# A change to a kernel

A Trainium2 kernel in raw Bass. Each change is traced through the code before it is run; then its result is given, and at the end why.

## The inputs

The reference program's inputs, by name, type and shape:

~~~text
L0_attn_a_x: float32 [8, 512, 128]
L0_attn_a_Wq: float32 [128, 128]
L0_attn_a_Wk: float32 [128, 128]
L0_attn_a_Wv: float32 [128, 128]
L0_attn_a_Wo: float32 [128, 128]
L0_attn_b_W_attn: float32 [384, 128]
L0_attn_b_W_out: float32 [128, 128]
L0_ffn_Ws: float32 [128, 8]
L0_ffn_bs: float32 [8]
L0_ffn_Wg: float32 [8, 128, 344]
L0_ffn_Wu: float32 [8, 128, 344]
L0_ffn_Wd: float32 [8, 344, 128]
L1_attn_a_Wk: float32 [128, 1024]
L1_attn_a_Wv: float32 [128, 1024]
L1_attn_a_Wq: float32 [128, 1024]
L1_attn_a_Wbeta: float32 [128, 16]
L1_attn_a_Wout: float32 [1024, 128]
L1_attn_b_Wq: float32 [128, 128]
L1_attn_b_Wk: float32 [128, 128]
L1_attn_b_Wv: float32 [128, 128]
L1_attn_b_Wp: float32 [128, 128]
L1_attn_b_bp: float32 [128]
L1_attn_b_rel_embed: float32 [256, 128]
L1_ffn_gate_w: float32 [8, 128]
L1_ffn_down_w: float32 [8, 64, 128]
L1_ffn_down_b: float32 [8, 64]
L1_ffn_up_w: float32 [8, 128, 64]
L1_ffn_up_b: float32 [8, 128]
~~~

## The kernel

This version passes the check below. Parts that the changes do not touch are left out, as marked.

~~~python
from contextlib import ExitStack
import concourse.bass as bass
from concourse import mybir
F32 = mybir.dt.float32
BF16 = mybir.dt.bfloat16
ACT = mybir.ActivationFunctionType
ALU = mybir.AluOpType
AX = mybir.AxisListType
P = 128
T = 512
NT = T // P
H = 16
HD = P // H
# ... lines 14 to 22 left out
G4 = 4
NG = H // G4
BLOCKS = [(0, 0), (0, 1), (0, 2), (0, 3), (1, 1), (1, 2), (1, 3), (3, 3), (2, 2), (2, 3)]
SLOT = {b: n for n, b in enumerate(BLOCKS)}
COLS = len(BLOCKS) * P
JOBS = [[0], [1, 3], [2]]
JOB_AT = [0, 512, 1024]
JOB_N = [512, 512, 256]
LAYERS = ["attn_a", "moe_1", "attn_b", "moe_2", "lin_attn", "adapter_1", "rel_attn", "adapter_2"]
def build(nc, a_x, a_wq, a_wk, a_wv, a_wo, b_wattn, b_wout, m_ws, m_bs, m_wg, m_wu, m_wd,
# ... lines 33 to 41 left out
    with ExitStack() as ctx:
        def sb(name, shape, dt=F32):
            return ctx.enter_context(nc.sbuf_tensor(name, shape, dt))
        def sem(name):
            return ctx.enter_context(nc.semaphore(name))
        ident = sb("ident", [P, P])
        identb = sb("identb", [P, P], BF16)
        mask_qk = sb("mask_qk", [P, P], BF16)
        mask_kq = sb("mask_kq", [P, P], BF16)
# ... lines 51 to 53 left out
        spread_q = sb("spread_q", [P, 3, H // 2, 2, 8, HD], BF16)
        spread_k = sb("spread_k", [P, 3, H // 2, 2, 8, HD], BF16)
        pick_max = sb("pick_max", [P, G4, P], BF16)
        head_of = sb("head_of", [P, H])
        pair_of = sb("pair_of", [P, 2])
        before = sb("before", [P, E, E])
# ... lines 60 to 62 left out
        relT = sb("relT", [P, 2, 3 * P], BF16)
# ... lines 64 to 90 left out
        def part(at, shape, dt=F32):
            n = 1
            for d in shape:
                n *= d
            words = n if dt == F32 else (n + 1) // 2
            assert at + words <= WORK, (at + words, WORK)
            ap = work[:, at:at + words]
            if dt != F32:
                ap = ap.bitcast(dt)
            if len(shape) > 1:
                names = "abcd"[:len(shape)]
                ap = ap.rearrange("p (" + " ".join(names) + ") -> p " + " ".join(names),
                                  **dict(zip(names[1:], shape[1:])))
            return ap, at + words
        NSTAGE = 3 + 1 + 4 + 2 + KD + KD
        stage, at = part(0, [NSTAGE, P])
        stage_gate, at = part(at, [P])
        q_st, at = part(0, [H // 2, T], BF16)
        k_st, at = part(at, [H // 2, T], BF16)
        ring_at = at
        res, at = part(ring_at, [2, T])
        k_parts, at = part(at, [3, T], BF16)
        q_parts, at = part(ring_at + 3072, [3, T + 2], BF16)
        qk_part = lambda w, n: (q_parts[:, n, 1:T + 1], k_parts[:, n, :])[w]
        prob, at = part(at, [2, COLS])
        neg_max, at = part(at, [2, NT, G4])
        max_res, at = part(at, [2, NT, G4])
# ... lines 118 to 124 stand in the diff
        sc, at = part(at2, [H, len(BLOCKS), P])
        r_neg_max, at = part(at, [2, NT])
        r_rden, at = part(at, [2, NT, G4])
        silu, at = part(0, [2, T])
        hidden, at = part(at, [2, NF, T])
        lg, at = part(at, [NT, E])
        gt, at = part(at, [NT, E, E])
        eq, at = part(at, [NT, E, E])
        rank, at = part(at, [NT, E])
        top, at = part(at, [NT])
        lgd, at = part(at, [NT, E])
        ex, at = part(at, [NT, E])
        mix, at = part(at, [NT, E])
        tot, at = part(at, [NT])
        l_qT, at = part(0, [NC2, T])
        l_kT, at = part(at, [NC2, T])
        l_k, at = part(at, [NT, H * DM])
        l_v, at = part(at, [NT, H * DM])
        l_vk, at = part(at, [NT, H * DM])
        l_sq, at = part(at, [2, T])
        l_sqk, at = part(at, [2, 512])
        l_wt, at = part(at, [2, 2, NT, P])
        l_st, at = part(at, [2, NT - 1, P])
        l_tmp, at = part(at, [2, NT, P])
        l_beta, at = part(at, [NT, H])
        l_ssum, at = part(at, [2, NT, H])
        l_rec, at = part(at, [2, NT, H])
        l_inv, at = part(at, [2, NT, H])
        pooled, at = part(0, [1])
        pool_rep, at = part(at, [P])
        d_hid, at = part(at, [KD, T])
        d_up, at = part(at, [KD, P])
        d_lg, at = part(at, [E])
        d_negm, at = part(at, [1])
        d_ex, at = part(at, [E])
        d_z, at = part(at, [1])
        d_p, at = part(at, [E])
        d_gt, at = part(at, [E, E])
        d_eq, at = part(at, [E, E])
        d_rank, at = part(at, [E])
        d_w, at = part(at, [E])
        d_s, at = part(at, [1])
        d_w4, at = part(at, [KD])
        d_wT, at = part(at, [P])
        psum = ctx.enter_context(nc.psum_tensor("banks", [P, 8, 512], F32))
        def bank(n):
            return psum[:, n, :]
# ... lines 172 to 188 left out
        a_hi = sem("attn_part_hi")
        a_res = sem("attn_part_rest")
        a_mid = sem("attn_part_mid")
        a_lo = sem("attn_part_lo")
        a_v = sem("attn_values")
        a_spread = sem("attn_spread")
        a_qst = sem("attn_q_stacked")
        a_kst = sem("attn_k_stacked")
# ... lines 197 to 204 left out
        a_cols = sem("attn_group_columns")
        a_rows = sem("attn_group_rows")
        a_o = sem("attn_heads_out")
        a_oT = sem("attn_out_transposed")
# ... lines 209 to 217 stand in the diff
        r_sum = sem("rel_scores_summed")
        r_sT = sem("rel_scores_transposed")
        r_max = sem("rel_row_max")
        r_p = sem("rel_probabilities")
        r_pT = sem("rel_prob_transposed")
        r_pTa = sem("rel_prob_columns_act")
        r_pTv = sem("rel_prob_columns_vec")
# ... lines 225 to 299 left out
        def _(sp):
            with nc.allow_non_contiguous_dma(reason="biases by partition"):
                for dst, src in loads:
                    sp.dma_start(dst, src).then_inc(loaded, 16)
# ... lines 304 to 311 left out
        def pool_norm(eng, n):
            eng.wait_ge(normed, 8 * n + 8)
            eng.tensor_scalar(rstd[:, :], moments[:, :, 1], EPS, None, ALU.add).then_inc(pool_step, 1)
            eng.wait_ge(pool_step, n + 1)
            eng.tensor_tensor(rstd[:, :], rstd[:, :], half[:, 0:1].to_broadcast([P, NT]),
                              ALU.pow).then_inc(rstd_ok, 1)
        def pool_split(eng, n):
# ... lines 319 to 331 stand in the diff
            for i in range(NC2):
                t, c = i // 2, i % 2
                eng.wait_ge(l_kv, i + 1)
# ... lines 335 to 337 left out
                eng.tensor_tensor(l_sqk[:, i % 2, :], k, k, ALU.mult).then_inc(l_sqks, 1)
            eng.wait_ge(l_bok, 1)
            for c in range(NC2 + 2):
                if c < NC2:
                    eng.wait_ge(l_vks, c + 1)
                    v = l_v[:, :, P * c:P * c + P].rearrange("p t (r d) -> p t r d", r=2)
                    eng.tensor_tensor(v, v, l_beta[:, :, 2 * c:2 * c + 2].unsqueeze(3)
                                      .to_broadcast([P, NT, 2, DM]), ALU.mult).then_inc(l_bv, 1)
                if c >= 2:
# ... lines 347 to 349 left out
                    eng.tensor_tensor(v, v, l_tmp[:, c % 2, :, :], ALU.add).then_inc(l_os, 1)
        @block.gpsimd
        def _(eng):
# ... lines 353 to 358 left out
            eng.memset(values[:, :, :, HD:HD + 1], 1.0).then_inc(zeroed, 1)
            eng.wait_ge(zeroed, len(zeros) + 7)
            for m in (ident, identb):
                eng.affine_select(out=m[:, :], in_=m[:, :], compare_op=ALU.not_equal, fill=1.0, base=0,
                                  pattern=[[-1, P]], channel_multiplier=1).then_inc(const, 1)
            eng.affine_select(out=mask_qk[:, :], in_=mask_qk[:, :], compare_op=ALU.is_ge, fill=MASKED, base=0,
                              pattern=[[-1, P]], channel_multiplier=1).then_inc(const, 1)
            eng.affine_select(out=mask_kq[:, :], in_=mask_kq[:, :], compare_op=ALU.is_ge, fill=MASKED, base=0,
                              pattern=[[1, P]], channel_multiplier=-1).then_inc(const, 1)
            eng.affine_select(out=keep_ge[:, :], in_=keep_ge[:, :], compare_op=ALU.is_ge, fill=0.0, base=0,
                              pattern=[[-1, P]], channel_multiplier=1).then_inc(const, 1)
            eng.affine_select(out=before[:, :, :], in_=before[:, :, :], compare_op=ALU.is_gt, fill=0.0, base=0,
                              pattern=[[1, E], [-1, E]], channel_multiplier=0).then_inc(const, 1)
            n_const = 6
            for spread, of_slot in ((spread_q, Q_PART), (spread_k, K_PART)):
                for slot, x_part in enumerate(of_slot):
                    v = spread[:, x_part, :, :, slot, :]
                    eng.affine_select(out=v, in_=v, compare_op=ALU.not_equal, fill=1.0, base=0,
                                      pattern=[[-16, H // 2], [-8, 2], [-1, HD]],
                                      channel_multiplier=1).then_inc(const, 1)
                    n_const += 1
            for p3 in range(3):
                eng.wait_ge(const, n_const)
                eng.affine_select(out=pick_max[:, :, :], in_=pick_max[:, :, :], compare_op=ALU.not_equal,
                                  fill=1.0, base=-G4 * p3, pattern=[[-1, G4], [0, P]],
                                  channel_multiplier=1).then_inc(const, 1)
                n_const += 1
            for tab, n, width in ((head_of, H, HD), (pair_of, 2, DM)):
                eng.affine_select(out=tab[:, :], in_=tab[:, :], compare_op=ALU.is_ge, fill=0.0, base=0,
                                  pattern=[[-width, n]], channel_multiplier=1).then_inc(const, 1)
                n_const += 1
                eng.wait_ge(const, n_const)
                eng.affine_select(out=tab[:, :], in_=tab[:, :], compare_op=ALU.is_gt, fill=0.0, base=width,
                                  pattern=[[width, n]], channel_multiplier=-1).then_inc(const, 1)
                n_const += 1
            assert n_const == CONSTS
            with eng.Fori(0, B) as b:
# ... lines 396 to 404 left out
                pool_norm(eng, 6)
                pool_split(eng, 2)
                pool_rel(eng)
# ... lines 408 to 431 stand in the diff
                    eng.wait_ge(a_s2, 3 * (H * n + G4 * (G - 1)))
                eng.activation(neg_maxT[0:3 * G4, G % 2, :], bank(6 + G % 2)[0:3 * G4, 0:T // 2].bitcast(BF16),
                               ACT.Copy).then_inc(a_mrow, 1)
            max_rows(0)
            for h in range(H):
                if h >= 2:
                    eng.wait_ge(a_pv, H * n + h - 1)
                for j in range(3):
                    eng.wait_ge(a_s2, 3 * (H * n + h) + j + 1)
                    eng.activation(prob[:, h % 2, JOB_AT[j]:JOB_AT[j] + JOB_N[j]],
                                   bank(3 + j)[:, 0:JOB_N[j]], ACT.Exp).then_inc(a_prob, 1)
# ... lines 443 to 448 left out
            eng.activation(xnT[:, :], bank(0), ACT.Copy).then_inc(a_oTs, 1)
# ... lines 450 to 458 left out
        def act_lin(eng):
            eng.wait_ge(l_bz, 1)
            eng.activation(l_beta[:, :, :], bank(6)[:, 0:NT * H].rearrange("p (t h) -> p t h", t=NT),
                           ACT.Exp, scale=-1.0).then_inc(l_be, 1)
            for i in range(2 * NC2):
                dst = (l_qT, l_kT)[i % 2][:, i // 2, :]
                eng.wait_ge(l_pq, i + 1)
                eng.activation(dst, bank(i % 2), ACT.Copy).then_inc(l_qk, 1)
# ... lines 467 to 473 left out
            def columns(c):
                eng.wait_ge(l_oT, c + 1)
                eng.activation(l_kT[:, c, :], bank(6 + c % 2), ACT.Copy).then_inc(l_oTs, 1)
            for c in range(NC2):
# ... lines 478 to 488 left out
                if c >= 2:
                    columns(c - 2)
            columns(NC2 - 2)
            columns(NC2 - 1)
        def act_adapter(eng, n):
# ... lines 494 to 496 left out
            for k in range(KD):
                eng.wait_ge(d_dn, KD * n + k + 1)
                eng.activation(d_hid[:, k, :], bank(k), ACT.Gelu, bias=down_b[:, k:k + 1]).then_inc(d_hs, 1)
# ... lines 500 to 511 stand in the diff
                    eng.wait_ge(r_pT, 3 * (h - 1))
                for n, (t, bk, col) in enumerate(ROW_JOBS):
                    eng.wait_ge(r_max, 4 * h + (3 if n == 1 else n + 1))
                    eng.activation(r_prob[:, h % 2, at[t]:at[t] + (t + 1) * P],
                                   bank(bk)[:, col:col + (t + 1) * P], ACT.Exp,
                                   bias=r_neg_max[:, h % 2, t:t + 1]).then_inc(r_p, 1)
            def columns(h):
                for j in range(2):
                    eng.wait_ge(r_pT, 3 * h + j + 1)
                    if h >= 2:
                        eng.wait_ge(a_pv, 2 * H + h - 1)
# ... lines 523 to 534 stand in the diff
        @block.scalar
        def _(eng):
            eng.wait_ge(weights, 6)
            with eng.Fori(0, B) as b:
                act_norm(eng, 0)
                act_attn(eng, 0, float(HD) ** -0.5)
# ... lines 541 to 543 left out
                act_attn(eng, 1, float(P) ** -0.5)
# ... lines 545 to 555 left out
                eng.wait_ge(started, b + 1)
        def pe_norm(eng, n):
            for t in range(NT):
# ... lines 559 to 565 stand in the diff
            for t in range(NT):
# ... lines 567 to 585 stand in the diff
                at = P * SLOT[(s, s)]
                m = eng.matmul(bank(bk)[row:row + HD + 1, P * s:T], values[:, s, h, :],
                               p_cols[:, h % 2, at:at + T - P * s], start=(s == 0), stop=(s == NT - 1))
            m.then_inc(a_pv, 1)
        def group_rows(eng, n, G, bk):
            eng.wait_ge(a_cols, NG * n + G + 1)
            for t in range(NT):
                m = eng.transpose(bank(bk)[:, P * t:P * t + P], xnT[:, P * t:P * t + P], ident[:, :])
            m.then_inc(a_rows, 1)
        def pe_out(eng, n, w, bias):
            eng.wait_ge(a_o, NG * (n + 1))
            for t in range(NT):
                m = eng.transpose(bank(0)[:, P * t:P * t + P], xn[:, t, :], ident[:, :])
# ... lines 599 to 604 left out
                    m = eng.matmul(bank(1)[:, P * t:P * t + P], ones[0:1, 0:P], bias, start=False, stop=True)
            m.then_inc(a_y, 1)
        def rows_of(G):
# ... lines 608 to 618 stand in the diff
                    if k == 2:
                        eng.wait_ge(a_v, n + 1)
                    if k >= 3:
                        eng.wait_ge(a_max, NROW * NG * n + k - 2)
                    for hh, t, col in rows_of(G)[i]:
                        h, N = G4 * G + hh, (t + 1) * P
                        eng.wait_ge(a_qst, H // 2 * n + h // 2 + 1)
                        eng.wait_ge(a_kst, H // 2 * n + h // 2 + 1)
                        eng.matmul(bank(k % 3)[:, col:col + N], stacked(q_st, h, slice(P * t, P * t + P)),
                                   stacked(k_st, h, slice(0, N)), start=True, stop=False)
                        m = eng.matmul(bank(k % 3)[:, col + N - P:col + N], identb[:, :], mask_qk[:, :],
                                       start=False, stop=True)
                    m.then_inc(a_s1, 1)
            def max_columns(G):
                eng.wait_ge(a_mparts, NG * n + G + 1)
                if G >= 2:
                    eng.wait_ge(a_o, NG * n + G - 1)
                for t in range(NT):
                    m = eng.transpose(bank(6 + G % 2)[0:3 * G4, P // 2 * t:P // 2 * (t + 1)].bitcast(BF16),
                                      max_part[:, G % 2, t, 0:3 * G4], identb[:, :])
                m.then_inc(a_maxT, 1)
            def score_columns(h):
                G, hh = h // G4, h % G4
                if hh == 0:
                    eng.wait_ge(a_mrow, NG * n + G + 1)
                for j in range(3):
                    if h >= 1:
                        eng.wait_ge(a_prob, 3 * (H * n + h - 1) + j + 1)
                    col = 0
                    for s in JOBS[j]:
                        N = T - P * s
                        eng.matmul(bank(3 + j)[:, col:col + N], stacked(k_st, h, slice(P * s, P * s + P)),
                                   stacked(q_st, h, slice(P * s, T)), start=True, stop=False)
                        eng.matmul(bank(3 + j)[:, col:col + P], identb[:, :], mask_kq[:, :],
                                   start=False, stop=False)
                        m = eng.matmul(bank(3 + j)[:, col:col + N], pick_max[:, hh, :],
                                       neg_maxT[:, G % 2, P * s:T], start=False, stop=True)
                        col += N
                    m.then_inc(a_s2, 1)
            def weigh(h):
# ... lines 659 to 678 stand in the diff
        def pe_moe(eng, n):
            eng.wait_ge(xnT_ok, 2 * n + 2)
            for t in range(NT):
# ... lines 682 to 793 left out
        def pe_adapter(eng, n):
# ... lines 795 to 800 left out
            eng.transpose(bank(5)[0:E, 0:P], d_w[:, :], ident[:, :]).then_inc(d_wTp, 1)
# ... lines 802 to 804 left out
            for t in range(NT):
                o = bank(4)[:, P * t:P * t + P]
                for k in range(KD):
                    eng.matmul(o, d_hid[:, k, P * t:P * t + P], d_up[:, k, :], start=(k == 0), stop=False)
# ... lines 809 to 848 stand in the diff
                    if h >= 1 and i != 2:
                        eng.wait_ge(r_p, 4 * (h - 1) + (1, 3, 3, 4)[i])
                    for s in range(t + 1):
                        m = eng.transpose(bank(bk)[:, col + P * s:col + P * s + P], sc[:, h, SLOT[(s, t)], :],
# ... lines 853 to 893 stand in the diff
        def _(eng):
            eng.wait_ge(loaded, LOADED)
            eng.wait_ge(const, CONSTS)
            for n in range(NSTAGE):
                m = eng.transpose(bank(n // 4)[:, P * (n % 4):P * (n % 4) + P], stage[:, n, :], ident[:, :])
                if n % 4 == 3 or n == NSTAGE - 1:
                    m.then_inc(stage_T, 1)
            eng.transpose(bank(6)[:, 0:E], stage_gate[0:E, :], ident[0:E, 0:E]).then_inc(stage_T, 1)
# ... lines 902 to 922 left out
        def _(eng):
# ... lines 924 to 930 left out
            def norm(n):
# ... lines 932 to 941 left out
                for t in range(NT):
                    eng.tensor_scalar(xn[:, t, :], x[:, t, :], moments[:, t, 0:1], rstd[:, t:t + 1],
                                      ALU.subtract, ALU.mult).then_inc(xn_ok, 1)
            def add_to_x(bk):
                eng.tensor_tensor(x[:, :, :], x[:, :, :], flat(bk), ALU.add).then_inc(x_done, 1)
            def parts_of_qk(n, scale):
                for w in range(2):
                    eng.wait_ge(a_hi, 2 * n + w + 1)
                    eng.scalar_tensor_tensor(out=res[:, w, :], in0=bank(w), scalar=(scale, 1.0)[w],
                                             in1=qk_part(w, 0), op0=ALU.mult,
                                             op1=ALU.subtract).then_inc(a_res, 1)
                if n == 2:
                    eng.memset(q_parts[:, 0:2, 0:1], 0.0).then_inc(r_shift, 1)
                eng.wait_ge(a_proj, 3 * n + 3)
                eng.tensor_copy(values[:, :, :, 0:HD], bank(2).rearrange("p (t h d) -> p t h d", t=NT, h=H))\
                   .then_inc(a_v, 1)
                for w in range(2):
                    eng.wait_ge(a_res, 2 * n + w + 1)
# ... lines 960 to 968 stand in the diff
                link(eng.reciprocal(inv[:, G % 2, :, :].unsqueeze(3), o[:, :, :, HD:HD + 1]))
                eng.tensor_tensor(
                    xn[:, :, HD * G4 * G:HD * G4 * (G + 1)].rearrange("p t (h d) -> p t h d", h=G4),
                    o[:, :, :, 0:HD], inv[:, G % 2, :, :].unsqueeze(3).to_broadcast([P, NT, G4, HD]),
                    ALU.mult).then_inc(a_o, 1)
            def attn(n, scale):
                parts_of_qk(n, scale)
                def row_max(G, jobs):
                    for i in jobs:
                        k = NROW * (NG * n + G) + i
                        eng.wait_ge(a_s1, k + 1)
                        job = rows_of(G)[i]
                        hh, t, _ = job[0]
                        src = bank((NROW * G + i) % 3)[:, 0:len(job) * (t + 1) * P]
                        src = src.rearrange("p (h k) -> p h k", h=len(job))
                        hs = slice(hh, hh + 2 * len(job) - 1, 2)
                        eng.tensor_reduce(neg_max[:, G % 2, t, hs], src, AX.X, ALU.max,
                                          negate=True).then_inc(a_max, 1)
                def split_max(G):
                    b = G % 2
                    eng.wait_ge(a_max, NROW * (NG * n + G + 1))
                    hi, mid, lo = (max_part[:, b, :, G4 * p:G4 * p + G4] for p in range(3))
                    link(eng.tensor_copy(hi, neg_max[:, b, :, :]))
# ... lines 992 to 1006 stand in the diff
                add_to_x(1)
            def moe(n):
# ... lines 1009 to 1011 left out
                eng.tensor_tensor(lgd[:, :, :], lg[:, :, :], top[:, :].unsqueeze(2).to_broadcast([P, NT, E]),
                                  ALU.subtract).then_inc(m_lgd, 1)
                mine = lg[:, :, :].unsqueeze(3).to_broadcast([P, NT, E, E])
                other = lg[:, :, :].unsqueeze(2).to_broadcast([P, NT, E, E])
# ... lines 1016 to 1026 left out
                eng.tensor_tensor(mix[:, :, :], mix[:, :, :], tot[:, :].unsqueeze(2).to_broadcast([P, NT, E]),
                                  ALU.mult).then_inc(m_mix, 1)
                def add(e):
                    eng.wait_ge(m_y, E * n + e + 1)
                    if e == 0:
                        eng.wait_ge(m_mix, n + 1)
                    else:
                        eng.wait_ge(m_acc, E * n + e)
                    for t in range(NT):
                        i = eng.scalar_tensor_tensor(out=x[:, t, :], in0=bank(4 + e % 2)[:, P * t:P * t + P],
                                                     scalar=mix[:, t, e:e + 1], in1=x[:, t, :],
                                                     op0=ALU.mult, op1=ALU.add)
                    i.then_inc(m_acc, 1)
                    if e == E - 1:
                        eng.wait_ge(m_acc, E * (n + 1))
                        eng.nop().then_inc(x_done, 1)
                for e in range(E):
                    for j, (_, w) in enumerate(FT):
# ... lines 1045 to 1049 left out
                        eng.tensor_tensor(hidden[0:w, e % 2, j, :], silu[0:w, i % 2, :], bank(2 + i % 2)[0:w, :],
                                          ALU.mult).then_inc(m_h, 1)
# ... lines 1052 to 1054 left out
            def lin():
# ... lines 1056 to 1058 left out
                for i in range(2 * NC2):
# ... lines 1060 to 1063 left out
                    if 1 <= i <= NC2:
                        j = i - 1
                        eng.wait_ge(l_sqks, j + 1)
                        eng.tensor_reduce(l_ssum[:, 1, j // 2, 8 * (j % 2):8 * (j % 2) + 8],
                                          l_sqk[:, j % 2, :].rearrange("p (h d) -> p h d", d=DM), AX.X,
                                          ALU.add).then_inc(l_ssk, 1)
# ... lines 1070 to 1084 left out
                def scale_values(c):
                    src = l_v[:, :, P * c:P * c + P].rearrange("p t (r d) -> p t r d", r=2)
                    dst = l_vk[:, :, P * c:P * c + P].rearrange("p t (r d) -> p t r d", r=2)
                    eng.tensor_tensor(dst, src,
                                      l_inv[:, 1, :, 2 * c:2 * c + 2].unsqueeze(3).to_broadcast([P, NT, 2, DM]),
                                      ALU.mult).then_inc(l_vks, 1)
                def mask_scores(c):
                    for r in range(2):
# ... lines 1093 to 1096 left out
                        eng.tensor_tensor(l_wt[:, c % 2, r, :, :], flat(r),
                                          keep_ge[:, :].unsqueeze(1).to_broadcast([P, NT, P]),
                                          ALU.mult).then_inc(l_wts, 1)
                def scale_out(c):
# ... lines 1101 to 1105 left out
                    eng.tensor_tensor(dst, o,
                                      l_inv[:, 0, :, 2 * c:2 * c + 2].unsqueeze(3).to_broadcast([P, NT, 2, DM]),
                                      ALU.mult).then_inc(l_ts, 1)
# ... lines 1109 to 1119 left out
            def adapter(n):
                eng.wait_ge(xnT_ok, (6, 8)[n])
                link(eng.tensor_reduce(pooled[:, 0:1], xnT[:, :], AX.X, ALU.add))
                eng.tensor_scalar(pool_rep[:, :], ones[:, :], pooled[:, 0:1], 1.0 / T, ALU.mult,
                                  ALU.mult).then_inc(d_pool, 1)
# ... lines 1125 to 1140 left out
                link(eng.tensor_scalar(d_s[:, 0:1], d_s[:, 0:1], 1e-8, None, ALU.add))
                link(eng.reciprocal(d_s[:, 0:1], d_s[:, 0:1]))
                eng.tensor_scalar(d_w[:, :], d_w[:, :], d_s[:, 0:1], None, ALU.mult).then_inc(d_ws, 1)
                eng.wait_ge(d_ws, n + 1)
                link(eng.tensor_scalar(d_w4[:, :], d_w[:, 0:E:2], pair_of[:, 0:1], None, ALU.mult))
                link(eng.scalar_tensor_tensor(out=d_w4[:, :], in0=d_w[:, 1:E:2], scalar=pair_of[:, 1:2],
                                              in1=d_w4[:, :], op0=ALU.mult, op1=ALU.add))
                for k in range(KD):
                    i = eng.tensor_scalar(d_up[:, k, :], upT[:, k, :], d_w4[:, k:k + 1], None, ALU.mult)
                i.then_inc(d_ups, 1)
                eng.wait_ge(d_y, n + 1)
# ... lines 1152 to 1191 stand in the diff
                        eng.tensor_reduce(r_neg_max[:, h % 2, t:t + 1], bank(bk)[:, col:col + (t + 1) * P], AX.X,
                                          ALU.max, negate=True).then_inc(r_max, 1)
                def column(h):
                    eng.wait_ge(r_pT, 3 * h + 3)
                    if h >= 2:
# ... lines 1197 to 1211 stand in the diff
            for n in range((NSTAGE + 3) // 4):
                eng.wait_ge(stage_T, n + 1)
            b4 = [bank(n).rearrange("p (j d) -> p j d", d=P) for n in range(8)]
            eng.tensor_copy(w_b[:, :, :], b4[0]).then_inc(weights, 1)
            eng.tensor_copy(w_r[:, :, :], b4[1]).then_inc(weights, 1)
            eng.tensor_copy(relT[:, 0, 0:2 * P], bank(2)[:, 0:2 * P]).then_inc(set_up, 1)
            eng.tensor_copy(relT[:, 0, 2 * P:3 * P], bank(2)[:, 0:P])
            eng.wait_ge(set_up, 1)
            eng.tensor_tensor(rel_res[:, :], bank(2)[:, 0:2 * P], relT[:, 0, 0:2 * P],
# ... lines 1221 to 1275 left out
~~~

## The check

Each version is built for the chip and then run in the instruction-level simulator with its race detector on. The run must end, and the outputs must be finite and agree with the reference within bounds. A version can fail by a data race, a semaphore race, a deadlock, NaN or inf, wrong values, a read of memory that it has not written, or a refusal by the build. The simulator fills memory that was never written with NaN and refuses most reads of bytes that still belong to an earlier tile. The race detector takes semaphore waits and drains, with what follows from them, as order. Queue order serves between TensorE's matmuls and transposes, except in the row-tile case below; on another engine it does not order a compute instruction's write after an earlier compute instruction's read, whatever the distance. It also counts as data races, when nothing orders them, two engines on one PSUM bank and 32-partition quadrant, reads included; two matmuls from different row tiles of one tiling mode into one bank and quadrant; and two Pool instructions in which different Q7 cores both read or both write the same 16 partitions, the cores being counted from each operand's start partition. A wait on an engine's compute instruction covers its earlier compute instructions. Most reads of SBUF or PSUM bytes last written under another tensor's name are refused, padding included.

## Change 1, to the kernel above

~~~diff
--- before.py
+++ after.py
@@ -118,7 +118,9 @@
         max_part, at = part(at, [2, NT, 4 * G4], BF16)
         rden, at = part(at, [2, NT, G4])
         IC = 16
-        q_masked, at = part(ring_at, [2, 2, IC, NT * H], BF16)
+        q_masked0, _ = part(ring_at, [2, IC, NT * H], BF16)
+        q_masked1, at = part(ring_at + 2 * T + 3 * T // 2, [2, IC, NT * H], BF16)
+        q_masked = (q_masked0, q_masked1)
         assert at <= ring_at + 3072
         r_prob, _ = part(ring_at, [2, COLS])
         r_probT, at2 = part(ring_at + 2 * COLS, [2, COLS])
@@ -209,9 +211,11 @@
         a_oTs = sem("attn_out_columns")
         a_y = sem("attn_out_projected")
         r_shift = sem("rel_q_shifted")
-        r_qm = sem("rel_q_masked")
+        r_qm = sem("rel_q_masked_vec")
+        r_qmp = sem("rel_q_masked_pool")
         r_rel_ok = sem("rel_products")
         r_even = sem("rel_even_blocks")
+        r_late = sem("rel_even_blocks_act")
         r_odd = sem("rel_odd_blocks")
         r_diag = sem("rel_diagonals")
         r_main = sem("rel_scores_qk")
@@ -319,13 +323,32 @@
             for w in range(2):
                 eng.wait_ge(a_res, 2 * n + w + 1)
                 eng.tensor_copy(qk_part(w, 1), res[:, w, :]).then_inc(a_mid, 1)
+        def mask_q(eng, c, n):
+            src = q_parts[:, n, 0:T].rearrange("p (t i) -> p i t", t=NT)[:, IC * c:IC * c + IC, :]
+            return eng.tensor_tensor(q_masked[c % 2][:, n, :, :].rearrange("p i (t h) -> p i t h", t=NT),
+                                     src.unsqueeze(3).to_broadcast([P, IC, NT, H]),
+                                     head_of[:, :].unsqueeze(1).unsqueeze(1).to_broadcast([P, IC, NT, H]),
+                                     ALU.mult)
         def pool_rel(eng):
+            def mask(c):
+                if c % 2 == 0:
+                    return
+                if c == 1:
+                    eng.wait_ge(r_shift, 1)
+                    eng.wait_ge(a_lo, 6)
+                else:
+                    eng.wait_ge(r_rel_ok, 2 * (IC // 8) * (c - 1))
+                mask_q(eng, c, 1).then_inc(r_qmp, 1)
+            mask(1)
             for c in range(P // IC):
+                if c + 2 < P // IC:
+                    mask(c + 2)
                 eng.wait_ge(r_even, IC // 8 * (c + 1))
-                for b in (0, 4, 7, 8):
+                for b, n in ((0, 1), (4, 1), (7, 1), (8, 1)):
                     v = sc[:, :, b, IC * c:IC * c + IC]
                     eng.affine_select(out=v, in_=v, compare_op=ALU.is_gt, fill=0.0, base=IC * c,
-                                      pattern=[[0, H], [1, IC]], channel_multiplier=-1).then_inc(r_diag, 1)
+                                      pattern=[[0, H], [1, IC]],
+                                      channel_multiplier=-1).then_inc(r_diag, 1)
         def pool_lin(eng):
             eng.wait_ge(xnT_ok, 5)
             eng.memset(l_st[:, :, :, :], 0.0).then_inc(l_zero, 1)
@@ -408,24 +431,28 @@
                 pool_norm(eng, 7)
                 eng.nop().then_inc(ended, 1)
                 eng.wait_ge(started, b + 1)
+        def spread_bank(n, i):
+            return (4 if n == 2 else 3) + i % 4
         def act_norm(eng, n):
             eng.wait_ge(xn_T, n + 1)
             eng.activation(xnT[:, :], bank(7), ACT.Copy).then_inc(xnT_ok, 1)
-        def act_parts(eng, n, scale):
+        def act_hi(eng, n, scale):
             eng.wait_ge(a_proj, 3 * n + 1)
             eng.activation(qk_part(0, 0), bank(0), ACT.Copy, scale=scale).then_inc(a_hi, 1)
             eng.wait_ge(a_proj, 3 * n + 2)
             eng.activation(qk_part(1, 0), bank(1), ACT.Copy).then_inc(a_hi, 1)
-            for g in range(H // 2):
-                eng.wait_ge(a_spread, H * n + 2 * g + 1)
-                eng.activation(q_st[:, g, :], bank(3 + 2 * g % 4), ACT.Copy).then_inc(a_qst, 1)
+        def act_stack(eng, n, g):
+            eng.wait_ge(a_spread, H * n + 2 * g + 1)
+            eng.activation(q_st[:, g, :], bank(spread_bank(n, 2 * g)), ACT.Copy).then_inc(a_qst, 1)
         def group_columns(eng, n, G, bk):
             eng.wait_ge(a_pv, H * n + G4 * (G + 1))
             if G >= 1:
                 eng.wait_ge(a_rows, NG * n + G)
             eng.activation(xnT[:, :], bank(bk), ACT.Copy).then_inc(a_cols, 1)
         def act_attn(eng, n, scale):
-            act_parts(eng, n, scale)
+            act_hi(eng, n, scale)
+            for g in range(H // 2):
+                act_stack(eng, n, g)
             def max_rows(G):
                 eng.wait_ge(a_maxT, NG * n + G + 1)
                 if G >= 2:
@@ -500,12 +527,18 @@
             eng.wait_ge(d_wTp, n + 1)
             eng.activation(d_wT[0:E, :], bank(5)[0:E, 0:P], ACT.Copy).then_inc(d_wTs, 1)
         def act_rel(eng):
-            act_parts(eng, 2, float(HD) ** -0.5)
+            act_hi(eng, 2, float(HD) ** -0.5)
             for i in range(P // 8):
+                q8 = slice(8 * i, 8 * i + 8)
+                eng.wait_ge(r_rel_ok, 2 * i + 1)
+                v = bank((2 * i) % 4).rearrange("p (i t h) -> p h t i", i=8, t=NT)
+                eng.activation(sc[:, :, 2:7:4, q8], v[:, :, 2:4, :], ACT.Copy).then_inc(r_late, 1)
                 eng.wait_ge(r_rel_ok, 2 * i + 2)
                 v = bank((2 * i + 1) % 4).rearrange("p (i t h) -> p h t i", i=8, t=NT)
-                eng.activation(sc[:, :, 1:10:4, 8 * i:8 * i + 8], v[:, :, 1:4, :], ACT.Copy)
-                eng.activation(sc[:, :, 3, 8 * i:8 * i + 8], v[:, :, 3, :], ACT.Copy).then_inc(r_odd, 1)
+                eng.activation(sc[:, :, 1:10:4, q8], v[:, :, 1:4, :], ACT.Copy)
+                eng.activation(sc[:, :, 3, q8], v[:, :, 3, :], ACT.Copy).then_inc(r_odd, 1)
+                if i % 2 == 0:
+                    act_stack(eng, 2, i // 2)
             def exps(h):
                 at = {0: 0, 1: P, 2: 3 * P, 3: 6 * P}
                 if h >= 2:
@@ -523,12 +556,12 @@
                     eng.activation(r_probT[:, h % 2, JOB_AT[j]:JOB_AT[j] + JOB_N[j]],
                                    bank(5 + (3 * h + j) % 2)[:, 0:JOB_N[j]], ACT.Copy).then_inc(r_pTa, 1)
             for i in range(1, H + 2):
+                if i >= G4 + 2 and (i - 2) % G4 == 0:
+                    group_columns(eng, 2, (i - 2) // G4 - 1, 7)
+                if i >= 2:
+                    columns(i - 2)
                 if i <= H:
                     exps(i - 1)
-                if i >= 2:
-                    columns(i - 2)
-                if i >= 4 and (i - 4) % G4 == G4 - 1:
-                    group_columns(eng, 2, (i - 4) // G4, 7)
             group_columns(eng, 2, NG - 1, 7)
             eng.wait_ge(a_oT, 3)
             eng.activation(xnT[:, :], bank(0), ACT.Copy).then_inc(a_oTs, 1)
@@ -559,7 +592,7 @@
                 eng.wait_ge(xn_ok, 4 * n + t + 1)
                 m = eng.transpose(bank(7)[:, P * t:P * t + P], xn[:, t, :], ident[:, :])
             m.then_inc(xn_T, 1)
-        def pe_stack(eng, n, w):
+        def pe_project(eng, n, w):
             eng.wait_ge(xnT_ok, (0, 2, 6)[n] + 1)
             eng.matmul(bank(0), w[:, 0, :], xnT[:, :], start=True, stop=True).then_inc(a_proj, 1)
             eng.matmul(bank(1), w[:, 1, :], xnT[:, :], start=True, stop=True).then_inc(a_proj, 1)
@@ -567,19 +600,19 @@
                 m = eng.matmul(bank(2)[:, P * t:P * t + P], xnT[:, P * t:P * t + P], w[:, 2, :],
                                start=True, stop=True)
             m.then_inc(a_proj, 1)
-            for i in range(H):
-                g, w2 = i // 2, i % 2
-                if g == 0:
-                    eng.wait_ge(a_hi, 2 * n + w2 + 1)
-                    eng.wait_ge(a_mid, 2 * n + w2 + 1)
-                    eng.wait_ge(a_lo, 2 * n + w2 + 1)
-                if i >= 4:
-                    eng.wait_ge((a_qst, a_kst)[w2], H // 2 * n + g - 1)
-                for x_part in range(3):
-                    spread = (spread_q, spread_k)[w2][:, x_part, g].rearrange("p r s d -> p (r s d)")
-                    m = eng.matmul(bank(3 + i % 4), spread, qk_part(w2, x_part),
-                                   start=(x_part == 0), stop=(x_part == 2))
-                m.then_inc(a_spread, 1)
+        def pe_spread(eng, n, i):
+            g, w2 = i // 2, i % 2
+            if g == 0:
+                eng.wait_ge(a_hi, 2 * n + w2 + 1)
+                eng.wait_ge(a_mid, 2 * n + w2 + 1)
+                eng.wait_ge(a_lo, 2 * n + w2 + 1)
+            if i >= 4:
+                eng.wait_ge((a_qst, a_kst)[w2], H // 2 * n + g - 1)
+            for x_part in range(3):
+                spread = (spread_q, spread_k)[w2][:, x_part, g].rearrange("p r s d -> p (r s d)")
+                m = eng.matmul(bank(spread_bank(n, i)), spread, qk_part(w2, x_part),
+                               start=(x_part == 0), stop=(x_part == 2))
+            m.then_inc(a_spread, 1)
         def weigh_columns(eng, bk, h, p_cols):
             row = 32 * (h % G4)
             for s in range(NT):
@@ -608,11 +641,12 @@
             return ([[(hh, 3, 0)] for hh in range(G4)] + [[(hh, 2, 0)] for hh in range(G4)] +
                     [[(r, t, 0), (r + 2, t, (t + 1) * P)] for t in (1, 0) for r in range(2)])
         NROW = len(rows_of(0))
+        FIRST_ROWS = [range(2 * i, 2 * i + 2) for i in range(NROW // 2)]
         def stacked(st, h, cols):
             r = h % 2
             return st[64 * r:64 * r + KROWS, h // 2, cols]
         def pe_attn(eng, n, w):
-            pe_stack(eng, n, w)
+            pe_project(eng, n, w)
             def score_rows(G, jobs):
                 for i in jobs:
                     k = NROW * G + i
@@ -659,20 +693,24 @@
                 G, hh = h // G4, h % G4
                 eng.wait_ge(a_prob, 3 * (H * n + h + 1))
                 weigh_columns(eng, 6 + G % 2, h, prob)
-            score_rows(0, range(NROW))
+            for g in range(H // 2):
+                pe_spread(eng, n, 2 * g)
+                pe_spread(eng, n, 2 * g + 1)
+                if g >= 2:
+                    score_rows(0, FIRST_ROWS[g - 2])
             max_columns(0)
-            chunks = [range(0, 3), range(3, 6), range(6, 9), range(9, NROW)]
+            chunks = [range(0, 4), range(4, 8), range(8, NROW), range(0)]
             for h in range(H):
                 G = h // G4
                 score_columns(h)
                 if G < NG - 1:
                     score_rows(G + 1, chunks[h % G4])
+                if h % G4 == G4 - 1 and G < NG - 1:
+                    max_columns(G + 1)
                 if h >= 1:
                     weigh(h - 1)
                 if h % G4 == 1 and G >= 1:
                     group_rows(eng, n, G - 1, 6 + (G - 1) % 2)
-                if h % G4 == G4 - 1 and G < NG - 1:
-                    max_columns(G + 1)
             weigh(H - 1)
             group_rows(eng, n, NG - 1, 6 + (NG - 1) % 2)
             pe_out(eng, n, w, None)
@@ -809,40 +847,47 @@
                 m = eng.matmul(o, d_wT[0:E, :], up_b[:, :], start=False, stop=True)
             m.then_inc(d_y, 1)
         def pe_rel(eng, w):
-            pe_stack(eng, 2, w)
+            pe_project(eng, 2, w)
+            eng.wait_ge(a_res, 6)
             eng.wait_ge(a_v, 3)
-            eng.wait_ge(a_qst, 3 * H // 2)
             for i in range(P // 8):
                 for par in range(2):
                     k = 2 * i + par
                     if i >= 2:
                         eng.wait_ge((r_even, r_odd)[par], i - 1)
-                    eng.wait_ge(r_qm, 2 * (8 * i // IC + 1))
+                    if i >= 2 and par == 0:
+                        eng.wait_ge(r_late, i - 1)
+                    c = 8 * i // IC
+                    eng.wait_ge(r_qm, c + 1 + c // 2 + 1)
+                    if c >= 1:
+                        eng.wait_ge(r_qmp, (c + 1) // 2)
                     for q in range(8 * i, 8 * i + 8):
                         first = (P * par - q) % (2 * P)
                         for n, (rp, qp) in enumerate([(0, 0), (0, 1), (1, 0)]):
                             m = eng.matmul(bank(k % 4)[:, 64 * (q % 8):64 * (q % 8) + 64],
-                                           relT[:, rp, first:first + P], q_masked[:, (q // IC) % 2, qp, q % IC, :],
+                                           relT[:, rp, first:first + P], q_masked[c % 2][:, qp, q % IC, :],
                                            start=(n == 0), stop=(n == 2))
                     m.then_inc(r_rel_ok, 1)
-            def qk(h):
-                for j in range(3):
-                    k = 3 * h + j
-                    if k >= 2:
-                        eng.wait_ge(r_sum, k - 1)
-                    else:
-                        eng.wait_ge(r_even, P // 8)
-                        eng.wait_ge(r_odd, P // 8)
-                        eng.wait_ge(a_kst, 3 * H // 2)
-                    col = 0
-                    for s in JOBS[j]:
-                        N = T - P * s
-                        eng.matmul(bank(k % 2)[:, col:col + N], stacked(k_st, h, slice(P * s, P * s + P)),
-                                   stacked(q_st, h, slice(P * s, T)), start=True, stop=False)
-                        m = eng.matmul(bank(k % 2)[:, col:col + P], identb[:, :], mask_kq[:, :],
-                                       start=False, stop=True)
-                        col += N
-                    m.then_inc(r_main, 1)
+                pe_spread(eng, 2, i)
+            def qk(h, j):
+                k = 3 * h + j
+                if k >= 2:
+                    eng.wait_ge(r_sum, k - 1)
+                else:
+                    eng.wait_ge(r_even, P // 8)
+                    eng.wait_ge(r_late, P // 8)
+                    eng.wait_ge(r_odd, P // 8)
+                    eng.wait_ge(a_qst, 3 * H // 2)
+                    eng.wait_ge(a_kst, 3 * H // 2)
+                col = 0
+                for s in JOBS[j]:
+                    N = T - P * s
+                    eng.matmul(bank(k % 2)[:, col:col + N], stacked(k_st, h, slice(P * s, P * s + P)),
+                               stacked(q_st, h, slice(P * s, T)), start=True, stop=False)
+                    m = eng.matmul(bank(k % 2)[:, col:col + P], identb[:, :], mask_kq[:, :],
+                                   start=False, stop=True)
+                    col += N
+                m.then_inc(r_main, 1)
             def rows(h):
                 eng.wait_ge(r_sum, 3 * (h + 1))
                 for i, (t, bk, col) in enumerate(ROW_JOBS):
@@ -853,41 +898,52 @@
                                           ident[:, :])
                     if i != 1:
                         m.then_inc(r_sT, 1)
-            def columns(h):
+            def columns(h, j):
                 at = {0: 0, 1: P, 2: 3 * P, 3: 6 * P}
-                eng.wait_ge(r_p, 4 * (h + 1))
-                for j in range(3):
-                    k = 3 * h + j
-                    if k >= 2:
-                        h2, j2 = (k - 2) // 3, (k - 2) % 3
-                        if j2 < 2:
-                            eng.wait_ge(r_pTa, 2 * h2 + j2 + 1)
-                        else:
-                            eng.wait_ge(r_pTv, h2 + 1)
-                    first = JOB_AT[j] // P
-                    for b in range(first, first + JOB_N[j] // P):
-                        s, t = BLOCKS[b]
-                        m = eng.transpose(bank(5 + k % 2)[:, P * (b - first):P * (b - first) + P],
-                                          r_prob[:, h % 2, at[t] + P * s:at[t] + P * s + P], ident[:, :])
-                    m.then_inc(r_pT, 1)
+                k = 3 * h + j
+                if j == 0:
+                    eng.wait_ge(r_p, 4 * (h + 1))
+                    if h >= G4 + 1 and h % G4 == 1:
+                        eng.wait_ge(a_o, 2 * NG + h // G4)
+                if k >= 2:
+                    h2, j2 = (k - 2) // 3, (k - 2) % 3
+                    if j2 < 2:
+                        eng.wait_ge(r_pTa, 2 * h2 + j2 + 1)
+                    else:
+                        eng.wait_ge(r_pTv, h2 + 1)
+                first = JOB_AT[j] // P
+                for b in range(first, first + JOB_N[j] // P):
+                    s, t = BLOCKS[b]
+                    m = eng.transpose(bank(5 + k % 2)[:, P * (b - first):P * (b - first) + P],
+                                      r_prob[:, h % 2, at[t] + P * s:at[t] + P * s + P], ident[:, :])
+                m.then_inc(r_pT, 1)
             def weigh(h):
                 G, hh = h // G4, h % G4
                 eng.wait_ge(r_pTa, 2 * h + 2)
                 eng.wait_ge(r_pTv, h + 1)
                 if hh == 0 and G >= 1:
-                    eng.wait_ge(a_o, 2 * NG + G)
+                    eng.wait_ge(a_cols, 2 * NG + G)
                 weigh_columns(eng, 7, h, r_probT)
-            for i in range(H + 3):
+            for i in range(H + 2):
+                h = i - 2
+                if h >= 0:
+                    columns(h, 0)
+                    columns(h, 1)
                 if i < H:
-                    qk(i)
+                    qk(i, 0)
+                if h >= 0:
+                    columns(h, 2)
+                if i < H:
+                    qk(i, 1)
+                if h >= G4 and h % G4 == 0:
+                    eng.wait_ge(r_pTa, 2 * h + 2)
+                    group_rows(eng, 2, h // G4 - 1, 5 + (3 * h + 1) % 2)
                 if 1 <= i <= H:
                     rows(i - 1)
-                if 2 <= i <= H + 1:
-                    columns(i - 2)
-                if i >= 4 and (i - 4) % G4 == G4 - 1:
-                    group_rows(eng, 2, (i - 4) // G4, 7)
-                if i >= 3:
-                    weigh(i - 3)
+                if i < H:
+                    qk(i, 2)
+                if h >= 0:
+                    weigh(h)
             group_rows(eng, 2, NG - 1, 7)
             pe_out(eng, 2, w, bp_row[:, :])
         @block.tensor
@@ -960,9 +1016,9 @@
                     eng.wait_ge(a_mid, 2 * n + w + 1)
                     eng.tensor_tensor(qk_part(w, 2), res[:, w, :], qk_part(w, 1),
                                       ALU.subtract).then_inc(a_lo, 1)
-                for g in range(H // 2):
-                    eng.wait_ge(a_spread, H * n + 2 * g + 2)
-                    eng.tensor_copy(k_st[:, g, :], bank(3 + (2 * g + 1) % 4)).then_inc(a_kst, 1)
+            def stack_k(n, g):
+                eng.wait_ge(a_spread, H * n + 2 * g + 2)
+                eng.tensor_copy(k_st[:, g, :], bank(spread_bank(n, 2 * g + 1))).then_inc(a_kst, 1)
             def heads_out(n, G, bk, inv):
                 eng.wait_ge(a_rows, NG * n + G + 1)
                 o = bank(bk).rearrange("p (t h d) -> p t h d", t=NT, h=G4)
@@ -992,15 +1048,18 @@
                     link(eng.tensor_tensor(max_res[:, b, :, :], neg_max[:, b, :, :], hi, ALU.subtract))
                     link(eng.tensor_copy(mid, max_res[:, b, :, :]))
                     eng.tensor_tensor(lo, max_res[:, b, :, :], mid, ALU.subtract).then_inc(a_mparts, 1)
-                row_max(0, range(NROW))
+                for g in range(H // 2):
+                    stack_k(n, g)
+                    if g >= 2:
+                        row_max(0, FIRST_ROWS[g - 2])
                 split_max(0)
                 for G in range(NG):
                     if G < NG - 1:
-                        row_max(G + 1, range(0, NROW // 2))
+                        row_max(G + 1, range(0, 8))
                     if G >= 1:
                         heads_out(n, G - 1, 6 + (G - 1) % 2, rden)
                     if G < NG - 1:
-                        row_max(G + 1, range(NROW // 2, NROW))
+                        row_max(G + 1, range(8, NROW))
                         split_max(G + 1)
                 heads_out(n, NG - 1, 6 + (NG - 1) % 2, rden)
                 eng.wait_ge(a_y, n + 1)
@@ -1152,40 +1211,37 @@
                 add_to_x(4)
             def rel():
                 parts_of_qk(2, float(HD) ** -0.5)
-                def mask_q(c):
+                def mask(c):
                     if c == 0:
                         eng.wait_ge(r_shift, 1)
-                        eng.wait_ge(a_spread, 3 * H)
                         eng.wait_ge(a_lo, 6)
                     if c >= 2:
                         eng.wait_ge(r_rel_ok, 2 * (IC // 8) * (c - 1))
-                    for n in range(2):
-                        src = q_parts[:, n, 0:T].rearrange("p (t i) -> p i t", t=NT)[:, IC * c:IC * c + IC, :]
-                        eng.tensor_tensor(q_masked[:, c % 2, n, :, :].rearrange("p i (t h) -> p i t h", t=NT),
-                                          src.unsqueeze(3).to_broadcast([P, IC, NT, H]),
-                                          head_of[:, :].unsqueeze(1).unsqueeze(1).to_broadcast([P, IC, NT, H]),
-                                          ALU.mult).then_inc(r_qm, 1)
-                mask_q(0)
-                mask_q(1)
+                    mask_q(eng, c, 0).then_inc(r_qm, 1)
+                    if c % 2 == 0:
+                        mask_q(eng, c, 1).then_inc(r_qm, 1)
+                mask(0)
+                mask(1)
                 for i in range(P // 8):
                     eng.wait_ge(r_rel_ok, 2 * i + 1)
                     v = bank((2 * i) % 4).rearrange("p (i t h) -> p h t i", i=8, t=NT)
                     q8 = slice(8 * i, 8 * i + 8)
                     eng.tensor_copy(sc[:, :, 0:9:4, q8], v[:, :, 0:3, :])
-                    eng.tensor_copy(sc[:, :, 7, q8], v[:, :, 3, :])
-                    eng.tensor_copy(sc[:, :, 2:7:4, q8], v[:, :, 2:4, :]).then_inc(r_even, 1)
-                    if i % 2 == 1 and i // 2 + 2 < P // IC:
-                        mask_q(i // 2 + 2)
+                    eng.tensor_copy(sc[:, :, 7, q8], v[:, :, 3, :]).then_inc(r_even, 1)
+                    if i % 2 == 1:
+                        if i // 2 + 2 < P // IC:
+                            mask(i // 2 + 2)
+                        stack_k(2, i // 2)
+                eng.wait_ge(r_late, P // 8)
                 eng.wait_ge(r_odd, P // 8)
                 eng.wait_ge(r_even, P // 8)
                 eng.wait_ge(r_diag, 4 * (P // IC))
-                def add(h):
-                    for j in range(3):
-                        k = 3 * h + j
-                        eng.wait_ge(r_main, k + 1)
-                        b = JOB_AT[j] // P
-                        v = sc[:, h, b:b + JOB_N[j] // P, :].rearrange("p b i -> p (b i)")
-                        eng.tensor_tensor(v, v, bank(k % 2)[:, 0:JOB_N[j]], ALU.add).then_inc(r_sum, 1)
+                def add(h, j):
+                    k = 3 * h + j
+                    eng.wait_ge(r_main, k + 1)
+                    b = JOB_AT[j] // P
+                    v = sc[:, h, b:b + JOB_N[j] // P, :].rearrange("p b i -> p (b i)")
+                    eng.tensor_tensor(v, v, bank(k % 2)[:, 0:JOB_N[j]], ALU.add).then_inc(r_sum, 1)
                 def row_max(h):
                     for i, (t, bk, col) in enumerate(ROW_JOBS):
                         eng.wait_ge(r_sT, 3 * h + (1, 2, 2, 3)[i])
@@ -1197,15 +1253,20 @@
                         eng.wait_ge(a_pv, 2 * H + h - 1)
                     eng.tensor_copy(r_probT[:, h % 2, JOB_AT[2]:JOB_AT[2] + JOB_N[2]],
                                     bank(5 + (3 * h + 2) % 2)[:, 0:JOB_N[2]]).then_inc(r_pTv, 1)
-                for i in range(H + 3):
+                for i in range(H + 2):
+                    h = i - 2
                     if i < H:
-                        add(i)
+                        add(i, 0)
+                    if h >= 0:
+                        column(h)
+                    if i < H:
+                        add(i, 1)
+                    if h >= G4 and h % G4 == 0:
+                        heads_out(2, h // G4 - 1, 5 + (3 * h + 1) % 2, r_rden)
                     if 1 <= i <= H:
                         row_max(i - 1)
-                    if 2 <= i <= H + 1:
-                        column(i - 2)
-                    if i >= 4 and (i - 4) % G4 == G4 - 1:
-                        heads_out(2, (i - 4) // G4, 7, r_rden)
+                    if i < H:
+                        add(i, 2)
                 heads_out(2, NG - 1, 7, r_rden)
                 eng.wait_ge(a_y, 3)
                 add_to_x(1)
~~~

### Trace

1. The hunks in order.
 - Work: `q_masked` splits into `q_masked0` at `ring_at` and `q_masked1` at `ring_at + 2 * T + 3 * T // 2`.
 - Semaphores: `r_qmp` and `r_late` are added.
 - Pool: a shared `mask_q`; `pool_rel` makes the n=1 mask of odd chunks.
 - Scalar: `spread_bank` (banks 4-7 for n=2, else 3-6); `act_parts` splits into `act_hi` and `act_stack`; `act_rel` copies blocks 2 and 6 of the even banks (`r_late`) and interleaves `act_stack`; in the head loop `columns` and `group_columns` come before `exps`.
 - Tensor: `pe_stack` splits into `pe_project` and `pe_spread`; `FIRST_ROWS` interleaves rows with spreads; `chunks` and `max_columns` move; `pe_rel` interleaves spreads, and `qk` and `columns` go per job; `group_rows` leaves bank 7 for bank 5 or 6.
 - Vector: `stack_k` interleaved; `row_max` splits at 8; `rel` drops the copy of blocks 2 and 6, and `add` goes per job.

2. Work space. With T=512, `res` is words 0-1024 past `ring_at`, `k_parts` 1024-1792, `q_parts` 3072-3843. Each `q_masked` half is 2·16·64 bf16, or 1024 words: half 0 is 0-1024, half 1 is 1792-2816, below the assert's 3072. Does half 0 overwrite a live `res`? Vector's `mask(0)` waits `a_lo, 6`, and each `a_lo` step followed a wait on Pool's `a_mid`, so both readers of `res` are finished. The interleaved spreads still read `k_parts`, which neither half touches.

3. Mask counts. Vector gives `r_qm` 2 for c=0, 1 for c=1, so totals run 2, 3, 5, 6. PE waits `c + 1 + c // 2 + 1`: 2, 3, 5, 6. For `r_qmp`, `(c + 1) // 2` gives 1 at c=1, 1 at c=2, 2 at c=3; Pool makes chunks 1, 3, 5, 7. Pool's rewrite at c=3 waits `r_rel_ok` 8, which is i=0..3, the whole of chunks 0 and 1. Pool reads the middle part it wrote itself; `a_lo` 6 implies `a_mid` completed, and `r_shift` covers the zero column. Operands are SBUF only, legal for Pool.

4. Can Pool's order deadlock? `mask(3)` comes in iteration c=1, after `r_even` 2 and before the wait for 4. PE needs it at i=6 only, and reaches i=3 without it. No cycle.

5. Attention start. With NROW=12, `FIRST_ROWS` is six pairs for g=2..7. Rows use banks 0-2, spreads 3-6. At k=3 PE waits `a_max` 1; Vector reduces jobs 0 and 1 after `stack_k(n, 2)`, whose spread precedes them in PE order. Banks 0 and 1 were read for the hi parts and `res`; the first spreads wait `a_lo`, so row 0 follows those reads.

6. Attention middle. For G=1, `row_max(2, 0..7)` matches PE chunks at h=4 and 5. `heads_out(0)` needs `group_rows(0)`, issued at h=5, before the 8-11 chunk of h=6. Then `max_columns(2)` at h=7 waits `a_mparts` and `a_o`, both reachable. No cycle is visible here.

7. Relative products. PE fills bank `k % 4`, k=2i+par, so even products use banks 0 and 2, and `r_rel_ok` becomes 2i+1 when the even one is ready. On reuse at i=2 it waits `r_even`, `r_odd` and `r_late` at 1, so the write after the reads is covered on all three sides.

 Now the readers of the even bank. Vector: `eng.wait_ge(r_rel_ok, 2 * i + 1)`, then `v = bank((2 * i) % 4)...`, with `eng.tensor_copy(sc[:, :, 0:9:4, q8], v[:, :, 0:3, :])` and block 7. Scalar: `eng.wait_ge(r_rel_ok, 2 * i + 1)`, then `v = bank((2 * i) % 4)...`, with `eng.activation(sc[:, :, 2:7:4, q8], v[:, :, 2:4, :], ACT.Copy).then_inc(r_late, 1)`.

 Do these two reads have an order? At i=0 both start at `r_rel_ok` 1 on bank 0, all 128 partitions. Scalar has no wait on `r_even`; its preceding work, `act_hi`, concerns earlier banks. Vector's only wait on `r_late` is `eng.wait_ge(r_late, P // 8)` after the whole loop. Vector's earlier masks put its start after `r_qm`, but nothing places its bank read before or after Scalar's. At i=7, bank 2, both start on `r_rel_ok` 15. At i=15, bank 2 again, both start on 31, and the same holds.

 The Trainium skill's PSUM page says that ScalarE and VectorE reads on one bank and quadrant collide, reads against reads included, even at disjoint columns. The check counts exactly that pair. The old code had only Vector read even banks and only Scalar read odd ones, so this pair is new.

8. SBUF side of the same copies. Scalar writes blocks 2 and 6, Vector 0, 4, 8 and 7, Pool edits 0, 4, 7 and 8 after `r_even`; no byte overlap. `r_even` sits on the second Vector copy, which covers the first. Vector's `add` waits `r_late` 16.

9. Interleaved stacks. `act_stack(2, g)` at i=2g needs spread i, issued after product i. PE's spread i≥4 waits stack g-2, done by iteration i-4 on Scalar and i-3 on Vector. No cycle. Banks 4-7 are apart from products on 0-3.

10. Heads loop. At h=4 `group_rows(0)` goes to bank 5+(13%2)=6, after `r_pTa` 10 has freed it; the next writer of bank 6, `columns(5, 0)` (k=15), waits `a_o` 9, which `heads_out(2, 0)` gives. Scalar's `group_columns(0)` needs `a_pv` from `weigh(3)`, issued one PE iteration earlier. `weigh(4)` waits `a_cols` 9. This closes.

11. Weighing. No refused operand or cycle appeared before the relative layer. The fault of step 7 exists on every schedule, since no semaphore chain joins the two reads in either direction; it comes on the first even product of the first batch. The forecast is a data race report on the PSUM bank shared by Scalar's `r_late` copy and Vector's `r_even` copies. Clearing of `r_late` and `r_qmp` is in omitted lines and is not counted.

Verdict before the run: it fails with a data race (chance of passing: 4 in 100).

### Result

The version failed with a data race.

~~~text
PsumBankConflict: PSUM bank conflict (core 0): Activation READ(banks) and the earlier DVE READ(banks) both use PSUM bank 0, partitions 0-31, and nothing orders them: the earlier instruction is DVE instruction #508 and engine Activation is only synchronized with DVE instructions through #505.
Prior Instruction I-6589 : DVE TensorCopy out=[dt.float32@work_set+10112:[[29900, 128], [1280, 16], [1, 8]]] in=[dt.float32@banks_set+48:[[4096, 128], [1, 16], [64, 8]]]  update:S[rel_even_blocks]++1
Current Instruction I-949 : ACT Activation wait:S[rel_products]>=1 out=[dt.float32@work_set+9472:[[29900, 128], [1280, 16], [512, 2], [1, 8]]] in=[dt.float32@banks_set+32:[[4096, 128], [1, 16], [16, 2], [64, 8]], 0, 1, 0] func=ActivationFunctionType.Copy  update:S[rel_even_blocks_act]++1
~~~

## Trying a fix

Step 7 found it: Activation I-949 is the `r_late` copy after `rel_products` 1, and DVE I-6589 is the block 7 copy raising `rel_even_blocks`, both on bank 0. An order is needed; waiting for `r_even` before Scalar's copy supplies it each round.

~~~diff
--- before.py
+++ after.py
@@ -533,4 +533,5 @@
                 eng.wait_ge(r_rel_ok, 2 * i + 1)
                 v = bank((2 * i) % 4).rearrange("p (i t h) -> p h t i", i=8, t=NT)
+                eng.wait_ge(r_even, i + 1)
                 eng.activation(sc[:, :, 2:7:4, q8], v[:, :, 2:4, :], ACT.Copy).then_inc(r_late, 1)
                 eng.wait_ge(r_rel_ok, 2 * i + 2)
~~~

Count `i + 1` covers both Vector copies of round i, and the Tensor engine's `r_late` wait already protects reuse of the bank. No cycle appears: Vector reaches round i needing spread i-1 at most, whose stack waits lie at least four rounds back on Scalar. The head loop's bank 6 handover also recounts cleanly. The remaining risk is a later fault hidden by this one, likely in the left-out clearing of `r_late` and `r_qmp`. Chance of passing: 83 in 100.

The patched version passed the check.

The pass confirms the added order. The fault is cured; the patched version was not run on a chip. It gives up the overlap of the two even-bank reads, and Scalar's odd copies now queue behind that wait. A wait for `r_late` at `i + 1` before Vector's copies should also serve; that was not run. "whose stack waits lie at least four rounds back on Scalar" holds for even spreads; odd ones wait for `a_kst`, raised by Vector. The clearing of `r_late` and `r_qmp` stands in left-out lines, so the forecast could only guess at it.

## Why change 1 failed

The check counts two engines on one PSUM bank and 32-partition quadrant, reads included, when nothing orders them. Before change 1 Vector itself copied blocks 2 and 6, so the products in an even bank had one reading engine.

A run on a chip could go wrong whenever the reads overlap: the Trainium skill's PSUM page gives `PSUM_COLLISION` and wrong data as measured for ScalarE-read with VectorE-read (this kernel: not run).

The trace in hindsight. The forecast was right, and step 7 decided it.

Two side claims are false. Step 1: "leaves bank 7 for bank 5 or 6"; h=4, 8, 12 give 13, 25, 37, all odd, so bank 6 each time, and the last group stays on 7. Step 4: "PE needs it at i=6 only"; chunk 3 serves i=6 and i=7. Step 9's "i-3 on Vector" is a bound that is not tight: an odd spread i=2g+1 waits for `stack_k` g-2, made at 2g-3, which is i-4. Two more are loosely worded. Step 7 says `act_hi` "concerns earlier banks", but it reads banks 0 and 1, so it concerns bank 0's earlier contents. Step 8's "no byte overlap" holds between Scalar and the other two; Pool edits the blocks 0, 4, 7 and 8 that Vector wrote, ordered by `r_even`. None alters the outcome.

Step 11 left the clearing of `r_late` and `r_qmp` to omitted lines. The first result settles the bank pair; the closings of steps 4, 6, 9 and 10 gain support from the patched version, which ran to the end.

To carry over. When two engines use one PSUM bank and 32-partition quadrant, reads included, check for an order between the two uses, by one semaphore or by a chain of them: waiting for the same TensorE increment orders neither against the other, and disjoint columns of the bank do not make it safe.
